# A change to a kernel

A Trainium2 kernel in raw Bass. Each change is traced through the code before it is run; then its result is given, and at the end why.

## The inputs

From the reference program:

~~~python
kernel_name = 'mk_early_fusion_embed_d1_tok_img768_r4_56ce98'
~~~

The reference program's inputs, by name, type and shape:

~~~text
x: float32 [8, 3, 96, 96]
x_txt: int32 [8, 128]
mask_BS_i1_0: int32 [8, 128]
L0_tok_conv_w: float32 [192, 3, 16, 16]
L0_tok_conv_b: float32 [192]
L0_tok_pos_table: float32 [1024, 192]
L0_txt_emb_word: float32 [8000, 192]
L0_txt_emb_pos: float32 [1024, 192]
L0_txt_emb_ln_s: float32 [192]
L0_txt_emb_ln_b: float32 [192]
L0_txt_Wq: float32 [4, 192, 192]
L0_txt_bq: float32 [4, 192]
L0_txt_Wk: float32 [4, 192, 192]
L0_txt_bk: float32 [4, 192]
L0_txt_Wv: float32 [4, 192, 192]
L0_txt_bv: float32 [4, 192]
L0_txt_Wo: float32 [4, 192, 192]
L0_txt_bo: float32 [4, 192]
L0_txt_ln1_s: float32 [4, 192]
L0_txt_ln1_b: float32 [4, 192]
L0_txt_W1: float32 [4, 192, 768]
L0_txt_b1: float32 [4, 768]
L0_txt_W2: float32 [4, 768, 192]
L0_txt_b2: float32 [4, 192]
L0_txt_ln2_s: float32 [4, 192]
L0_txt_ln2_b: float32 [4, 192]
L0_attn_w_q: float32 [192, 192]
L0_attn_w_k: float32 [192, 192]
L0_attn_w_v: float32 [192, 192]
L0_attn_w_o: float32 [192, 192]
L0_attn_b_o: float32 [192]
L0_ffn_in_weight: float32 [768, 192]
L0_ffn_in_bias: float32 [768]
L0_ffn_out_weight: float32 [768, 192]
~~~

## The kernel

This version passes the check below. Parts that the changes do not touch are left out, as marked.

~~~python
from contextlib import ExitStack
import numpy as np
import concourse.bass as bass
from concourse import mybir
F32 = mybir.dt.float32
F32R = mybir.dt.float32r
I32 = mybir.dt.int32
U32 = mybir.dt.uint32
ALU = mybir.AluOpType
ACT = mybir.ActivationFunctionType
AX_X = mybir.AxisListType.X
B, T, D, H, HD, L, FF = 8, 128, 192, 12, 16, 4, 768
IMG_SIDE, PATCH, CH = 96, 16, 3
NI = (IMG_SIDE // PATCH) ** 2
N = NI + T
NH = N // 2
KT, KD = 2, 96
PT = 2 * N
RUN = N // 4
R, PADH = 4, 32
QKP = H * PADH
FC = FF // 128
# ... lines 23 to 26 left out
STEPS = L * PAIRS
# ... lines 28 to 38 left out
JR, JC = 3, 6
JT = 8
def program(nc, a_, out):
    ctx = ExitStack()
    with ctx:
        def sb(name, shape, dt=F32):
            return ctx.enter_context(nc.sbuf_tensor(name, shape, dt))
        def sem(name):
            return ctx.enter_context(nc.semaphore(name))
        def sems(name, n):
            return [sem(f"{name}{i}") for i in range(n)]
        ident = sb("ident", [128, 128])
        ones_row = sb("ones_row", [1, 128])
        neg_half = sb("neg_half", [128, 3])
        eps = sb("eps", [128, 2, 3])
        table = sb("table", [1, 1])
        tick = sb("tick", [128, 1])
        sel = sb("sel", [128, 2])
# ... lines 57 to 63 stand in the diff
        ln2 = sb("ln2", [128, 2, D])
        jwqkv = sb("jwqkv", [KD, KT, 3 * D])
        jwqv = sb("jwqv", [KD, KT, H, 2, HD])
        jwo = sb("jwo", [KD + 1, KT, D])
        jw1 = sb("jw1", [KD + 1, KT, FF])
        jw2 = sb("jw2", [128, FC, D])
# ... lines 70 to 93 left out
        hT = sb("hT", [KD + 1, KT, 2 * T])
# ... lines 95 to 106 left out
        rden = sb("rden", [128, TS, R])
        att = sb("att", [128, 2, D])
        aT = sb("aT", [KD + 1, KT, 2 * T])
        z1 = sb("z1", [128, 2, D])
# ... lines 111 to 119 stand in the diff
        ve = [sb(f"ve{i}", [128, 2]) for i in range(2)]
        rs = [sb(f"rs{i}", [128, 2]) for i in range(2)]
        xst = sb("xst", [128, 3, 6])
        xmv = sb("xmv", [128, 3, 2])
# ... lines 124 to 126 left out
        xT = sb("xT", [KD, KT, 2, N])
# ... lines 128 to 135 left out
        jaT = sb("jaT", [KD + 1, KT, PT])
# ... lines 137 to 142 left out
        jx1T = sb("jx1T", [KD + 1, KT, PT])
        jf = sb("jf", [128, FC, PT])
        jout = sb("jout", [128, 3, D])
        TILES = ((0, 128, 0), (1, 128, T + IP), (2, IP, T))
        banks_s = ctx.enter_context(nc.psum_tensor("banks_s", [128, 4, 512], F32))
        banks_m = ctx.enter_context(nc.psum_tensor("banks_m", [128, 4, 512], F32))
        bank = [banks_s[:, i, :] for i in range(4)] + [banks_m[:, i, :] for i in range(4)]
        TXT = bank[4:8]
        def last_qk_at(s):
            return TXT[3] if isinstance(s, int) and s == 0 else TXT[2]
        def score_bank(i):
            return bank[(0, 1, 2, 3, 2, 3)[i]]
        def turned_bank(i):
# ... lines 156 to 163 stand in the diff
        def words_in(q):
            return bank[7][:, 0:2 * D]
        def image_in(q):
            return bank[(6, 4, 3)[q]][0:IP, 0:D]
        LAST = PAIRS - 1
        GROUPS = ((slice(0, T), TILES[0:1]), (slice(T, PT), TILES[1:3]))
        LAST_UP = (((6, 0, 4), (7, 4, 2)), ((3, 0, 2), (0, 2, 2), (5, 4, 2)))
        s_ids, s_embtab, s_conv = (sem(f"s_{n}_loaded") for n in ("ids", "embtab", "conv"))
        s_mask = sems("s_mask_loaded", 2)
        s_jw = sem("s_joint_weights_loaded")
        s_words = sems("s_words_loaded", PAIRS)
        dma_w = {n: sem(f"s_dma_{n}") for n in ("wqk", "wv", "wo", "ln1", "w1", "w2", "ln2")}
        ok_w = {n: sem(f"s_ok_{n}") for n in ("wqk", "wv", "wo", "ln1", "w1", "w2", "ln2")}
        s_sel = sem("s_head_selectors")
        s_ident, s_vset, s_pset = sem("s_ident"), sem("s_vector_constants"), sem("s_pool_constants")
        s_ids_step, s_rows = sem("s_ids_step"), sem("s_rows_ready")
        s_e = sems("s_embedding_step", 4)
        s_img_ps = sems("s_img_psum", 2)
        s_evar, s_erstd = sem("s_evar"), sem("s_erstd")
        s_mask0, s_band, s_mask_ok = sem("s_mask0"), sem("s_band"), sem("s_mask_ready")
        s_img = [sem(f"s_img_ready{i}") for i in range(2)]
        s_hid = sem("s_hid_ready")
        s_pair_in, s_hT_ps, s_hT = sem("s_pair_in"), sem("s_hT_psum"), sem("s_hT")
        s_qk_ps = sem("s_qk_psum")
        s_qk8, s_q4, s_k4 = sem("s_first_queries_and_keys"), sem("s_last_queries"), sem("s_last_keys")
# ... lines 189 to 192 left out
        s_v_ps, s_va = sem("s_v_psum"), sem("s_va")
        s_score, s_masked, s_max, s_centred, s_prob, s_pT_ps, s_pT, s_pv = (sem(f"s_{n}") for n in (
# ... lines 195 to 197 left out
        s_ot, s_ob = sem("s_weighed_copied"), sem("s_weighed_turned_back")
        def both(s, n):
            return 2 * s + n + 1
        s_norm = sems("s_norm", 3)
        s_att, s_aT_ps, s_aT, s_wo_ps = sem("s_att"), sem("s_aT_psum"), sem("s_aT"), sem("s_wo_psum")
        s_z = sems("s_z", 2)
# ... lines 204 to 210 stand in the diff
        j_score, j_max, j_prob_s, j_pT_ps, j_pT, j_pv = (sem(f"j_{n}") for n in ("score", "max", "prob", "pT_ps", "pT", "pv"))
        j_pT_dve = sem("j_pT_by_vector")
        def nth(b, i):
# ... lines 214 to 219 left out
        j_ot, j_ob, j_rden, j_att, j_aT_ps, j_aT, j_wo_ps = (sem(f"j_{n}") for n in ("ot", "ob", "rden", "att", "aT_ps", "aT", "wo_ps"))
        def third(q, t):
            return 3 * q + t + 1
        j_z, j_st, j_mv, j_ve, j_rs, j_n = (sem(f"j_{n}") for n in ("z", "stats", "mean_var", "var_eps", "rstd", "norm"))
        j_x1T_ps, j_x1T, j_up, j_gelu, j_down, j_out = (sem(f"j_{n}") for n in ("x1T_ps", "x1T", "up", "gelu", "down", "out"))
        block = ctx.enter_context(nc.Block())
        @block.sync
        def _(sp):
            sp.dma_start(ids[:], a_["ids"]).then_inc(s_ids, 16)
            sp.dma_start(emb_pos[:], a_["emb_pos"]).then_inc(s_embtab, 16)
# ... lines 230 to 242 stand in the diff
                        for lo, n, at in ((0, H, 0), (H + 8, 4, D), (H, 8, D + 64)):
                            sp.dma_start(wqk[rows_, k, at:at + n * HD].rearrange("p (n d) -> p n d", n=n), once[:, lo:lo + n, 0, :]).then_inc(dma_w[name], 16)
                elif name in ("ln1", "ln2"):
                    src = a_[name][bass.ds(l, 1)].rearrange("o a d -> (o a) d").partition_broadcast(128)
                    sp.dma_start({"ln1": ln1, "ln2": ln2}[name][:], src).then_inc(dma_w[name], 16)
# ... lines 248 to 255 stand in the diff
                sp.wait_ge(dma_w[name], (l + 1) * landings[name])
                sp.sem_inc(ok_w[name], PAIRS)
            sp.dma_start(key_mask[:, 0:2, :], a_["mask"][0:2].partition_broadcast(128)).then_inc(s_mask[0], 16)
            load("wqk", 0)
            load("wv", 0)
            sp.dma_start(key_mask[:, 2:B, :], a_["mask"][2:B].partition_broadcast(128)).then_inc(s_mask[1], 16)
            sp.dma_start(patches, a_["patches"].rearrange("(c p) t -> p c t", p=128)).then_inc(s_conv, 16)
            sp.dma_start(conv_w, a_["conv_w"].rearrange("(c p) t -> p c t", p=128)).then_inc(s_conv, 16)
            sp.dma_start(conv_b[:], a_["conv_b"]).then_inc(s_conv, 16)
            sp.dma_start(img_pos[:], a_["img_pos"]).then_inc(s_conv, 16)
            loaded("wqk", 0)
            loaded("wv", 0)
            for name, _ in weights[2:]:
                load(name, 0)
            for name, _ in weights[2:]:
                loaded(name, 0)
            sp.dma_start(jwqkv[:], a_["jwqkv"]).then_inc(s_jw, 16)
            for dst, name in ((jwo, "jwo"), (jw1, "jw1")):
                for rows_ in (slice(0, KD), slice(KD, KD + 1)):
                    sp.dma_start(dst[rows_], a_[name][rows_]).then_inc(s_jw, 16)
            sp.dma_start(jw2[:], a_["jw2"].rearrange("(c p) d -> p c d", p=128)).then_inc(s_jw, 16)
            for k in range(KT):
                for c, lo in ((0, 0), (1, 2 * D)):
                    sp.dma_start(jwqv[:, k, :, c, :], a_["jwqkv"][:, k, lo:lo + D].rearrange("p (h d) -> p h d", h=H)).then_inc(s_jw, 16)
            with sp.Fori(1, L) as l:
                for name, last_use in weights:
                    sp.wait_ge(last_use, PAIRS * each.get(name, 1) * l + before.get(name, 0))
                    load(name, l)
                    loaded(name, l)
            for q in range(PAIRS):
                for u in range(2):
                    sp.wait_ge(j_out, third(q, u))
                    sp.dma_start(out[2 * q + u, NI:N], jout[:, u, :]).then_inc(s_stored, 16)
                sp.wait_ge(j_out, third(q, 2))
                for u in range(2):
                    sp.dma_start(out[2 * q + u, 0:NI], jout[u * NI:(u + 1) * NI, 2, :]).then_inc(s_stored, 16)
            sp.wait_ge(s_stored, 64 * PAIRS)
        @block.gpsimd
        def _(pool):
# ... lines 295 to 300 left out
            def e_rstd_of(p):
                pool.wait_ge(s_e[2], p + 1)
                g.tensor_scalar(e_var[:, 2 * p:2 * p + 2], e_mv[:, 2 * p:2 * p + 2, 1], EPS_TXT, None, ALU.add).then_inc(s_evar, 1)
                pool.wait_ge(s_evar, p + 1)
                g.tensor_tensor(e_rstd[:, 2 * p:2 * p + 2], e_var[:, 2 * p:2 * p + 2], neg_half[:, 0:2], ALU.pow).then_inc(s_erstd, 1)
            def stage(s):
                pool.wait_ge(s_hid, s + 1)
                if not isinstance(s, int) or s > 1:
                    pool.wait_ge(s_hT_ps, s)
                g.tensor_copy(pair_in[:], hid[:, bass.ds(s, 1), :, :].rearrange("p o u d -> p (o u) d")).then_inc(s_pair_in, 1)
            def rstd(which, done):
                pool.wait_ge(s_mv[which], done)
                g.tensor_tensor(ve[which][:], mv[which][:, :, 1], eps[:, 0, 0:2], ALU.add).then_inc(s_ve[which], 1)
                pool.wait_ge(s_ve[which], done)
                g.tensor_tensor(rs[which][:], ve[which][:], neg_half[:, 0:2], ALU.pow).then_inc(s_rs[which], 1)
            def centre_steps(s, lo, hi):
                for i in range(lo, hi):
                    pool.wait_ge(s_max, group(s, i))
                    m = mx[:, i, :].unsqueeze(2).to_broadcast([128, R, T])
                    g.tensor_tensor(ps[i][:], ps[i][:], m, ALU.subtract).then_inc(s_centred, 1)
            def with_bias(y):
# ... lines 322 to 328 stand in the diff
                    e_rstd_of(2)
                if not first:
                    rstd(0, s)
# ... lines 332 to 334 left out
                if second:
                    e_rstd_of(3)
                if not first and not second:
                    rstd(1, s - 1)
                if not last and (not isinstance(s, int) or s + 2 < STEPS):
# ... lines 340 to 366 left out
            def x_rstd(n):
                pool.wait_ge(x_mv, n + 1)
                g.tensor_tensor(xve[:], xmv[:, :, 1], eps[:, 1, :], ALU.add).then_inc(x_ve, 1)
                pool.wait_ge(x_ve, n + 1)
                g.tensor_tensor(xrs[:], xve[:], neg_half[:], ALU.pow).then_inc(x_rs, 1)
            def j_rstd(q, tiles=slice(0, 3), n=None):
                n = q + 1 if n is None else n
                pool.wait_ge(j_mv, n)
                g.tensor_tensor(jve[:, tiles], jmv[:, tiles, 1], eps[:, 1, tiles], ALU.add).then_inc(j_ve, 1)
# ... lines 376 to 387 left out
            j_rstd(2)
            j_rstd(LAST, slice(0, 1), LAST + 1)
            j_rstd(LAST, slice(1, 3), LAST + 2)
# ... lines 391 to 396 stand in the diff
                    act.wait_ge(s_score, scored(s - 1, 0))
                a.activation(q8[:], TXT[2][:, 0:2 * T].rearrange("p (u t) -> p u t", u=2), ACT.Copy)
                for j in range(2):
                    i = a.activation(k8[:, :, j, :], TXT[2][:, 2 * T:4 * T].rearrange("p (u t) -> p u t", u=2), ACT.Copy, scale=sel[:, j:j + 1])
                i.then_inc(s_qk8, 1)
            def last_queries(s, first):
                act.wait_ge(s_qk_ps, half_qk(s, 1))
                if not first:
                    act.wait_ge(s_score, scored(s - 1, 1))
                a.activation(q4[:], last_qk_at(s)[0:64, 0:2 * T].rearrange("p (u t) -> p u t", u=2), ACT.Copy).then_inc(s_q4, 1)
            def values(s, first):
                act.wait_ge(s_v_ps, s + 1)
                if not first:
                    act.wait_ge(s_pv, both(s - 1, 1))
                a.activation(va[:, :, :, 0:HD], TXT[1][:, 0:2 * D].rearrange("p (u h d) -> p u h d", u=2, h=H), ACT.Copy).then_inc(s_va, 1)
            def weighed_out(y, first):
                for n, (lo, hi) in enumerate(((0, 4), (4, TS))):
# ... lines 414 to 416 left out
                    a.activation(ot[:, lo:hi, :], weighed[:, lo * T:hi * T].rearrange("p (i t) -> p i t", t=T), ACT.Copy).then_inc(s_ot, 1)
            def transposed_attention(y, first):
                act.wait_ge(s_aT_ps, y + 1)
                if not first:
# ... lines 421 to 430 stand in the diff
            def prob_T(s, i, first):
                act.wait_ge(s_pT_ps, group(s, i))
                if not first:
                    act.wait_ge(s_pv, both(s - 1, 1))
                a.activation(pT[i][:].rearrange("p r t -> p (r t)"), turned_bank(i), ACT.Copy).then_inc(s_pT, 1)
            def step(s, first, second=False, last=False):
                if not first:
                    weighed_out(s - 1, second)
# ... lines 439 to 441 left out
                if not first:
                    transposed_attention(s - 1, second)
                prob_T(s, 0, first)
                prob_T(s, 1, first)
                prob(s, 2)
# ... lines 447 to 454 stand in the diff
                if not last:
                    first_queries_and_keys(s + 1, False)
                prob(s, 4)
                if not last:
                    last_queries(s + 1, False)
                prob(s, 5)
                if not first:
                    gelu(s - 1, 0, second)
# ... lines 463 to 469 left out
            act.wait_ge(s_z[1], 1)
            a.activation(table[:], ones_row[0:1, 0:1], ACT.Exp)
            def masks_of_layers(layers):
                rest = mask[:].rearrange("p (l q) u t -> p l (q u) t", l=L)[:, layers]
                a.activation(rest, mask0[:].unsqueeze(1).to_broadcast([128, layers.stop - layers.start, B, T]), ACT.Copy).then_inc(s_mask_ok, 1)
            def masks_of_steps(lo, hi):
# ... lines 476 to 481 stand in the diff
            step(0, True)
            step(1, False, second=True)
            with act.Fori(2, STEPS - 1) as s:
                step(s, False)
            step(STEPS - 1, False, last=True)
            weighed_out(STEPS - 1, False)
            def j_queries_and_values(n, half, at):
# ... lines 489 to 492 left out
                a.activation(jqv[n % 2].rearrange("p u (t c) -> p u t c", c=H)[:, :, :, JC * half:JC * half + JC],
                             bank[at][:, 0:JR * N].rearrange("p (u t c) -> p u t c", u=2, c=JC), ACT.Copy).then_inc(j_qv, 1)
            def j_keys(n, half, at):
# ... lines 496 to 498 left out
                a.activation(jk[n % 2].rearrange("p u (t c) -> p u t c", c=H)[:, :, :, JC * half:JC * half + JC],
                             bank[at][:, 0:JR * N].rearrange("p (u t c) -> p u t c", u=2, c=JC), ACT.Copy, scale=-SCALE).then_inc(j_k, 1)
            def j_values(n, third_, at):
# ... lines 502 to 504 left out
                to = jva[n % 2][:].rearrange("p u k l r d -> p (u k l) r d")[:, 4 * third_:4 * third_ + 4, :, 0:HD]
                a.activation(to, bank[at][0:NH, :].rearrange("p (i r d) -> p i r d", i=4, r=R)[:, :, :, HD:STRIP], ACT.Copy).then_inc(j_va, 1)
# ... lines 507 to 515 left out
            def j_prob_T(b, *tiles):
                if b:
                    act.wait_ge(j_pv, b)
                for i in tiles:
                    act.wait_ge(j_pT_ps, nth(b, i))
                    r, half = i % 4, i // 4
                    to = jpT[:, :, JR * r:JR * r + JR, half * NH:(half + 1) * NH].rearrange("p k l t -> p l k t")
                    a.activation(to, bank[r][0:NH, 0:JR * N].rearrange("p (l k t) -> p l k t", l=JR, k=2), ACT.Copy).then_inc(j_pT, 1)
            def j_weighed(b):
# ... lines 525 to 528 left out
                src = bank[0 if b == B - 1 else 4][:, 0:JR * N].rearrange("p (l t) -> p l t", l=JR)
                a.activation(jot[:, :, T + u * NI:T + (u + 1) * NI], src[:, :, 0:NI], ACT.Copy)
                a.activation(jot[:, :, u * (T + IP):u * (T + IP) + T], src[:, :, NI:N], ACT.Copy).then_inc(j_ot, 1)
            def j_transposed_attention(q):
# ... lines 533 to 535 left out
                a.activation(jaT[0:KD], banks_m[0:KD, 0:2, 0:PT], ACT.Copy).then_inc(j_aT, 1)
            def j_last_transposed_attention(g):
                cols, at = GROUPS[g][0], (4, 3)[g]
# ... lines 539 to 541 left out
                a.activation(jaT[0:KD, :, cols], bank[at][0:KD, 0:2 * n].rearrange("p (k t) -> p k t", k=KT), ACT.Copy).then_inc(j_aT, 1)
            def j_last_gelu(g, i):
                cols = GROUPS[g][0]
                at, c, n = LAST_UP[g][i]
# ... lines 546 to 548 left out
                a.activation(jf[:, c:c + n, cols], bank[at][:, 0:n * w].rearrange("p (m t) -> p m t", m=n), ACT.Gelu).then_inc(j_gelu, 1)
            def j_gelu_of(q, i):
# ... lines 551 to 554 left out
                a.activation(jf[:, JR * c:JR * c + JR, half * N:(half + 1) * N], bank[UP_IN[i]][:, 0:JR * N].rearrange("p (m t) -> p m t", m=JR),
                             ACT.Gelu).then_inc(j_gelu, 1)
# ... lines 557 to 641 left out
        def _(dve):
            v = nc.vector
            v.memset(ones_row[:], 1.0).then_inc(s_z[1], 1)
            v.memset(tick[:], 0.0)
            dve.wait_ge(s_ids, 16)
            v.tensor_scalar(ids_low[:], ids[:], 0, VOCAB, ALU.is_lt, ALU.mult).then_inc(s_ids_step, 1)
            dve.wait_ge(s_ids_step, 1)
            v.tensor_tensor(ids_up[:], ids[:], ids_low[:], ALU.add).then_inc(s_ids_step, 1)
            dve.wait_ge(s_ids_step, 2)
            v.tensor_scalar(rows[:], ids_up[:], VOCAB - 1, 0, ALU.min, ALU.max).then_inc(s_rows, 1)
            v.memset(va[:, :, :, HD:VA], 1.0)
            v.memset(va[:, :, :, VA:STRIP], 0.0)
            for t_ in jva:
                v.memset(t_[:, :, :, :, :, HD:VA], 1.0)
# ... lines 656 to 662 stand in the diff
                two = slice(2 * p, 2 * p + 2)
                dve.wait_ge(s_words[p], 32)
                v.tensor_tensor(words[:, two, :], words[:, two, :], emb_pos[:].unsqueeze(1).to_broadcast([T, 2, D]), ALU.add).then_inc(s_e[0], 1)
                dve.wait_ge(s_e[0], p + 1)
# ... lines 667 to 673 left out
            def embed_norm(p):
                dve.wait_ge(s_e[2], p + 1)
                for b in (2 * p, 2 * p + 1):
                    i = v.scalar_tensor_tensor(words[:, b, :], words[:, b, :], e_mv[:, b, 0:1], emb_ln[:, 0, :], ALU.subtract, ALU.mult)
# ... lines 678 to 680 left out
                for b in (2 * p, 2 * p + 1):
                    i = v.scalar_tensor_tensor(hid[:, p, b % 2, :], words[:, b, :], e_rstd[:, b:b + 1], emb_ln[:, 1, :], ALU.mult, ALU.add)
                i.then_inc(s_hid, 1)
            def mask_of(part, lo, hi):
                dve.wait_ge(s_mask[part], 16)
                v.tensor_scalar(mask0[:, lo:hi, :], key_mask[:, lo:hi, :], 0, MASKED, ALU.is_le, ALU.mult).then_inc(s_mask0, 1)
            mask_of(0, 0, 2)
# ... lines 688 to 698 stand in the diff
                    dve.wait_ge(s_score, scored(s - 1, 1))
                v.tensor_tensor(k4[:], last_qk_at(s)[64:128, 0:2 * T].rearrange("p (u t) -> p u t", u=2).unsqueeze(2).to_broadcast([64, 2, 2, T]),
                                sel[64:128, :].unsqueeze(1).unsqueeze(3).to_broadcast([64, 2, 2, T]), ALU.mult).then_inc(s_k4, 1)
            def mask_and_max(s, i, first):
# ... lines 703 to 705 left out
                m = mask[:, bass.ds(s, 1), :, :].rearrange("p o u t -> p (o u) t").unsqueeze(2).to_broadcast([128, 2, 2, T])
                v.tensor_tensor(ps[i][:].rearrange("p (u j) t -> p u j t", u=2), score_bank(i).rearrange("p (u j t) -> p u j t", u=2, j=2),
                                m, ALU.add).then_inc(s_masked, 1)
                dve.wait_ge(s_masked, group(s, i))
                v.tensor_reduce(mx[:, i, :], ps[i][:], AX_X, ALU.max).then_inc(s_max, 1)
            def padded_keys(s):
                dve.wait_ge(s_max, group(s, TS - 1))
                v.tensor_scalar(pad_sum[:], mx[:], 0.5 * MASKED, float(PADKEYS), ALU.is_lt, ALU.mult).then_inc(s_norm[0], 1)
            def normalise(s, first):
# ... lines 715 to 717 left out
                v.tensor_tensor(den[:], o[:, :, :, HD], pad_sum[:], ALU.add).then_inc(s_norm[1], 1)
# ... lines 719 to 728 left out
            def residual(w, y, ps_, other):
                v.tensor_tensor((z1, z2)[w][:], ps_[:, 0:2 * D].rearrange("p (u d) -> p u d", u=2), other, ALU.add).then_inc(s_z[w], 1)
            def stats(w, y):
                dve.wait_ge(s_z[w], y + 1 + w)
# ... lines 733 to 740 left out
            def centred_and_scaled(w, y, ln):
                z, n_ = (z1, z2)[w], (n1, n2)[w]
                dve.wait_ge(s_mv[w], y + 1)
                dve.wait_ge(ok_w[("ln1", "ln2")[w]], y + 1)
                for u in range(2):
                    i = v.scalar_tensor_tensor(n_[:, u, :], z[:, u, :], mv[w][:, u, 0:1], ln[:, 0, :], ALU.subtract, ALU.mult)
                i.then_inc(s_scl[w], 1)
            def divided_and_shifted(w, y, ln, dst, done):
                n_ = (n1, n2)[w]
                dve.wait_ge(s_scl[w], y + 1)
                dve.wait_ge(s_rs[w], y + 1)
                for u in range(2):
                    i = v.scalar_tensor_tensor(dst(u), n_[:, u, :], rs[w][:, u:u + 1], ln[:, 1, :], ALU.mult, ALU.add)
                i.then_inc(done, 1)
            def first_sum(y):
                dve.wait_ge(s_wo_ps, y + 1)
                residual(0, y, TXT[3], hid[:, bass.ds(y, 1), :, :].rearrange("p o u d -> p (o u) d"))
                stats(0, y)
            def first_norm(y, first):
                centred_and_scaled(0, y, ln1)
# ... lines 761 to 772 stand in the diff
                residual(1, y, down_at(y), h1b[:])
            def second_norm(y):
                centred_and_scaled(1, y, ln2)
                divided_and_shifted(1, y, ln2, lambda u: hid[:, bass.ds(y + PAIRS, 1), u, :].rearrange("p o d -> p (o d)"), s_hid)
            def image_sum(c):
                dve.wait_ge(s_img_ps[c], 1)
                v.tensor_tensor(img[:, 2 * c:2 * c + 2, :], TXT[IMG_AT[c]][0:IP, 0:2 * D].rearrange("p (c d) -> p c d", c=2),
                                img_pos[:].unsqueeze(1).to_broadcast([IP, 2, D]), ALU.add).then_inc(s_img[c], 1)
            def step(s, first, second=False, last=False):
                mask_and_max(s, 0, first)
                mask_and_max(s, 1, first)
                if not first:
                    normalise(s - 1, second)
                mask_and_max(s, 2, first)
                mask_and_max(s, 3, first)
                if first:
                    embed_sum(2)
# ... lines 790 to 799 stand in the diff
                if not first and not second:
                    second_sum(s - 2)
                    stats(1, s - 2)
# ... lines 803 to 805 left out
                if second:
                    embed_sum(3)
                    image_sum(0)
                if not last:
# ... lines 810 to 812 left out
                if second:
# ... lines 814 to 818 left out
            def x_stats(n):
                dve.wait_ge(s_hid, STEPS + n + 1)
# ... lines 821 to 828 left out
            def x_apply(n):
# ... lines 830 to 833 left out
                for t, rows_, _ in TILES:
                    i = v.tensor_scalar(xn[0:rows_, t, :], joint_in(n, t), xmv[0:rows_, t, 0:1], xrs[0:rows_, t:t + 1], ALU.subtract, ALU.mult)
                i.then_inc(x_n, 1)
            def xT_copy(n, at):
# ... lines 838 to 840 left out
                src = (banks_s if at < 4 else banks_m)[0:KD, at % 4:at % 4 + 2, :]
                v.tensor_copy(xT[:, :, :, 0:NI], src[:, :, T:T + IP].rearrange("p k (u t) -> p k u t", u=2))
                for u in range(2):
                    i = v.tensor_copy(xT[:, :, u, NI:N], src[:, :, u * (T + IP):u * (T + IP) + T])
                i.then_inc(x_T, 1)
# ... lines 846 to 852 stand in the diff
            last_keys(0, True)
            mask_of(1, 2, B)
            dve.wait_ge(s_mask_ok, 1)
            step(0, True)
            dve.wait_ge(s_mask_ok, 2)
            step(1, False, second=True)
# ... lines 859 to 861 left out
            step(STEPS - 1, False, last=True)
# ... lines 863 to 869 left out
            def j_prob_T(b, *tiles):
                dve.wait_ge(j_pv, b)
                for i in tiles:
                    dve.wait_ge(j_pT_ps, nth(b, i))
                    r, half = i % 4, i // 4
                    to = jpT[:, :, JR * r:JR * r + JR, half * NH:(half + 1) * NH].rearrange("p k l t -> p l k t")
                    v.tensor_copy(to, bank[r][0:NH, 0:JR * N].rearrange("p (l k t) -> p l k t", l=JR, k=2)).then_inc(j_pT_dve, 1)
            def j_normalise(q, t):
                rows_ = TILES[t][1]
                dve.wait_ge(j_ob, third(q, t))
                at = (4, 5, 6)[t] if q < LAST else (5, 1, 2)[t]
# ... lines 881 to 885 left out
                v.tensor_tensor(jatt[0:rows_, t, :].rearrange("p (r l d) -> p l r d", r=R, l=JR), o[:, :, :, 0:HD],
                                jrden[0:rows_, t].unsqueeze(3).to_broadcast([rows_, JR, R, HD]), ALU.mult).then_inc(j_att, 1)
# ... lines 888 to 906 left out
            def j_first_sum_of_image(q):
# ... lines 908 to 910 left out
                v.tensor_tensor(jz[q % 2][0:IP, 2, :], bank[6][0:IP, 0:D], img[:, q, :], ALU.add).then_inc(j_z, 1)
                j_stats(q, TILES, q + 1)
            def j_last_first_sum(g):
                dve.wait_ge(j_wo_ps, 2 * LAST + g + 1)
                if g == 0:
                    dve.wait_ge(j_out, third(LAST - 2, 2))
                    dve.wait_ge(j_n, LAST - 1)
                    v.tensor_tensor(jz[LAST % 2][:, 0, :], bank[4][:, 0:D], hid[:, STEPS + LAST, 0, :], ALU.add).then_inc(j_z, 1)
                else:
                    v.tensor_tensor(jz[LAST % 2][:, 1, :], bank[4][:, 0:D], hid[:, STEPS + LAST, 1, :], ALU.add)
                    v.tensor_tensor(jz[LAST % 2][0:IP, 2, :], bank[4][0:IP, D:2 * D], img[:, LAST, :], ALU.add).then_inc(j_z, 1)
# ... lines 922 to 930 left out
            def j_last_x1T_copy(g):
                cols, at = GROUPS[g][0], (5, 2)[g]
# ... lines 933 to 936 left out
                v.tensor_copy(jx1T[0:KD, :, cols], bank[at][0:KD, 0:2 * n].rearrange("p (k t) -> p k t", k=KT)).then_inc(j_x1T, 1)
            def j_last_sum(t):
                rows_, at = TILES[t][1], (1, 2, 4)[t]
                dve.wait_ge(j_down, 2 * LAST + t + 1)
                dve.wait_ge(s_stored, 64 * LAST)
                v.tensor_tensor(jout[0:rows_, t, :], bank[at][0:rows_, 0:D], jz[LAST % 2][0:rows_, t, :], ALU.add).then_inc(j_out, 1)
# ... lines 943 to 950 left out
            def j_x1T_copy(q):
# ... lines 952 to 954 left out
                v.tensor_copy(jx1T[0:KD], banks_m[0:KD, 2:4, 0:PT]).then_inc(j_x1T, 1)
            def j_sum_words(z):
# ... lines 957 to 959 left out
                v.tensor_tensor(jout[:, 0:2, :], words_in(z).rearrange("p (u d) -> p u d", u=2), jz[z % 2][:, 0:2, :], ALU.add).then_inc(j_out, 2)
            def j_sum_image(z):
                dve.wait_ge(j_down, 2 * z + 2)
                v.tensor_tensor(jout[0:IP, 2, :], image_in(z), jz[z % 2][0:IP, 2, :], ALU.add).then_inc(j_out, 1)
# ... lines 964 to 1035 left out
        def _(pe):
# ... lines 1037 to 1052 left out
            def transposed(src, dst, n, done):
                for k in range(KT):
                    for u in range(2):
                        i = t.transpose(dst[0:KD, (2 * k + u) * n:(2 * k + u + 1) * n], src[:, u, k * KD:(k + 1) * KD], ident[0:n, 0:n])
                i.then_inc(done, 1)
            def kdim(k):
                return KD + k
            def project_in(s):
                if isinstance(s, int) and s == 0:
                    pe.wait_ge(s_hid, 1)
                else:
                    pe.wait_ge(s_pair_in, s)
                    pe.wait_ge(s_q4, s)
                    pe.wait_ge(s_k4, s)
                transposed(hid[:, 0] if isinstance(s, int) and s == 0 else pair_in, TXT[2], T, s_hT_ps)
            def project_qk8(s):
                pe.wait_ge(s_hT, s + 1)
                pe.wait_ge(ok_w["wqk"], s + 1)
# ... lines 1071 to 1074 left out
                i.then_inc(s_qk_ps, 1)
            def project_qk4(s):
# ... lines 1077 to 1080 left out
                i.then_inc(s_qk_ps, 1)
            def project_v(s, older=True):
                pe.wait_ge(ok_w["wv"], s + 1)
                if older:
                    pe.wait_ge(s_gelu[1], s - 1)
# ... lines 1086 to 1089 left out
                i.then_inc(s_v_ps, 1)
            def score(s, g, first):
# ... lines 1092 to 1095 left out
                else:
                    pe.wait_ge(s_q4, s + 1)
                    pe.wait_ge(s_k4, s + 1)
# ... lines 1099 to 1106 left out
            def transpose_probs(s, i):
# ... lines 1108 to 1110 left out
                for r in range(R):
                    m = t.transpose(turned_bank(i)[:, r * T:(r + 1) * T], ps[i][:, r, :], ident[:])
                m.then_inc(s_pT_ps, 1)
            def weigh(y):
                pe.wait_ge(s_va, y + 1)
                pe.wait_ge(s_pT, group(y, TS - 1))
                if isinstance(y, int) and y == 0:
# ... lines 1118 to 1123 stand in the diff
                for i in range(TS):
                    for r in range(R):
                        u, h = head_of(i, r)
                        m = t.matmul(weighed[STRIP * r:STRIP * r + STRIP, i * T:(i + 1) * T], va[:, u, h, :], pT[i][:, r, :], start=True, stop=True)
                    if i in (3, TS - 1):
                        m.then_inc(s_pv, 1)
            def turn_back(y):
                for n in range(TS):
                    if n in (0, 4):
                        pe.wait_ge(s_ot, both(y, n // 4))
                    m = t.transpose(weighed[:, n * T:(n + 1) * T], ot[:, n, :], ident[:])
                m.then_inc(s_ob, 1)
            def transpose_attention(y, last=False):
                pe.wait_ge(s_att, y + 1)
                if not last:
                    pe.wait_ge(s_va, y + 2)
                else:
                    pe.wait_ge(s_gelu[1], y)
                transposed(att, TXT[1], T, s_aT_ps)
            def project_out(y):
                pe.wait_ge(s_aT, y + 1)
                pe.wait_ge(ok_w["wo"], y + 1)
                for u in range(2):
                    for k in range(KT):
                        i = t.matmul(TXT[3][:, u * D:(u + 1) * D], aT[0:kdim(k), k, u * T:(u + 1) * T], wo[0:kdim(k), k, :],
                                     start=(k == 0), stop=(k == 1))
# ... lines 1150 to 1169 stand in the diff
                    for c in range(3):
                        pe.wait_ge(s_gelu[c], y + 1)
                    pe.wait_ge(ok_w["w2"], y + 1)
                for c in range(FC):
                    i = t.matmul(down_at(y)[:, u * D:(u + 1) * D], f[:, c, u * T:(u + 1) * T], w2[:, c, :], start=(c == 0), stop=(c == FC - 1))
                if u == 1:
                    i.then_inc(s_down, 1)
            def step(s, first=False, second=False, last=False):
                y = None if first else s - 1
                z = None if first or second else s - 2
# ... lines 1180 to 1203 left out
                if z is not None:
                    mlp_down(z, 1)
                if second:
# ... lines 1207 to 1212 left out
                    embed_patches(3)
                if y is not None:
                    mlp_in(y)
# ... lines 1216 to 1230 stand in the diff
            project_qk4(0)
            step(0, first=True)
            step(1, second=True)
            with pe.Fori(2, STEPS - 1) as s:
                step(s)
            step(STEPS - 1, last=True)
            def in_transposed(src, at):
                for k in range(KT):
                    for t, rows_, lo in TILES:
                        i = t_.transpose(bank[at + k][0:KD, lo:lo + rows_], src[0:rows_, t, k * KD:(k + 1) * KD], ident[0:rows_, 0:rows_])
                return i
            t_ = t
            def j_inputs(n, at):
                pe.wait_ge(x_n, n + 1)
                in_transposed(xn, at).then_inc(x_T_ps, 1)
            def j_project(n, half, at, keys):
# ... lines 1247 to 1255 left out
                i.then_inc(j_k_ps if keys else j_qv_ps, 1)
            def j_turn_values(n, third_, at):
                pe.wait_ge(j_qv, 2 * n + 2)
                for i in range(4):
                    u, kl = (4 * third_ + i) // JC, (4 * third_ + i) % JC
                    lo = (kl % JR) * N + (kl // JR) * NH
# ... lines 1262 to 1288 left out
            def j_weigh(b):
# ... lines 1290 to 1294 left out
                at = 0 if b == B - 1 else 4
# ... lines 1296 to 1301 left out
            def j_turn_back(q, t, at):
                _, rows_, lo = TILES[t]
# ... lines 1304 to 1315 left out
            def j_project_image(q):
                _, rows_, lo = TILES[2]
# ... lines 1318 to 1331 left out
            def j_mlp_down(q, t):
                _, rows_, lo = TILES[t]
                if t == 0:
                    pe.wait_ge(j_gelu, 4 * q + 4)
                to = words_in(q)[:, t * D:(t + 1) * D] if t < 2 else image_in(q)
# ... lines 1337 to 1340 left out
            def last_transposed(src, g, at):
                n = GROUPS[g][0].stop - GROUPS[g][0].start
                for k in range(KT):
                    for t, rows_, lo in GROUPS[g][1]:
                        lo = k * n + lo - GROUPS[g][0].start
# ... lines 1346 to 1362 left out
            def j_last_up(g, i):
                cols = GROUPS[g][0]
                w = cols.stop - cols.start
                at, c, n = LAST_UP[g][i]
# ... lines 1367 to 1372 left out
            def j_last_down(t):
                _, rows_, lo = TILES[t]
# ... lines 1375 to 1392 left out
            pe.wait_ge(s_gelu[2], STEPS - 1)
# ... lines 1394 to 1398 left out
            j_transpose_probs(0, 0, 1)
            pe.wait_ge(x_T, 2)
            mlp_in(STEPS - 1)
# ... lines 1402 to 1410 stand in the diff
            j_transpose_probs(0, 6, 7)
            pe.wait_ge(j_qv, 4)
            j_project(1, 0, 4, True)
# ... lines 1414 to 1416 left out
            pe.wait_ge(s_z[1], STEPS)
# ... lines 1418 to 1422 left out
            j_turn_values(1, 1, 6)
            j_transpose_probs(1, 2)
            pe.wait_ge(j_va, third(1, 0))
# ... lines 1426 to 1432 stand in the diff
            j_inputs(2, 4)
            for u in range(2):
                mlp_down(STEPS - 1, u)
            j_transpose_probs(1, 4, 5, 6, 7)
            def j_even(p):
# ... lines 1438 to 1454 left out
                if p == 1:
                    pe.wait_ge(s_z[1], STEPS + 1)
# ... lines 1457 to 1543 left out
def kernel(**inputs):
# ... lines 1545 to 1547 left out
    def tiles(w, bias=None):
# ... lines 1549 to 1559 left out
    at = np.searchsorted(np.arange(1 / 32, 1, 1 / 32, dtype=np.float32), np.arange(0, 1 - 1e-6, 1 / side, dtype=np.float32), side="right")
# ... lines 1561 to 1573 left out
        "wqkv": np.stack([np.concatenate([tiles(heads(txt("Wq")[l]), heads(txt("bq")[l])), tiles(heads(txt("Wk")[l]), heads(txt("bk")[l])),
                                          tiles(txt("Wv")[l], txt("bv")[l])], 2) for l in range(L)]),
        "wo": np.stack([tiles(txt("Wo")[l], txt("bo")[l]) for l in range(L)]),
        "w1": np.stack([tiles(txt("W1")[l], txt("b1")[l]) for l in range(L)]),
# ... lines 1578 to 1593 left out
~~~

## The check

Each version is built for the chip and then run in the instruction-level simulator with its race detector on. The run must end, and the outputs must be finite and agree with the reference within bounds. A version can fail by a data race, a semaphore race, a deadlock, NaN or inf, wrong values, a read of memory that it has not written, or a refusal by the build. The simulator fills memory that was never written with NaN and refuses most reads of bytes that still belong to an earlier tile.

## Change 1, to the kernel above

~~~diff
--- before.py
+++ after.py
@@ -57,7 +57,8 @@
         wqk = sb("wqk", [KD + 1, KT, 2 * D])
         wv = sb("wv", [KD + 1, KT, D])
         wo = sb("wo", [KD + 1, KT, D])
-        w1 = sb("w1", [KD + 1, KT, FF])
+        w1 = sb("w1", [128, FF + FF // 2])
+        b1 = sb("b1", [128, FC])
         w2 = sb("w2", [128, FC, D])
         b2 = sb("b2", [128, D])
         ln1 = sb("ln1", [128, 2, D])
@@ -111,9 +112,9 @@
         z2 = sb("z2", [128, 2, D])
         n1 = sb("n1", [128, 2, D])
         n2 = sb("n2", [128, 2, D])
-        h1 = sb("h1", [128, 2, D])
+        h1 = sb("h1", [128, 2, 256])
         h1b = sb("h1b", [128, 2, D])
-        h1T = sb("h1T", [KD + 1, KT, 2 * T])
+        h1T = sb("h1T", [128, 2, 2 * T])
         f = sb("f", [128, FC, 2 * T])
         st = [sb(f"st{i}", [128, 2, 6]) for i in range(2)]
         mv = [sb(f"mv{i}", [128, 2, 2]) for i in range(2)]
@@ -156,8 +157,16 @@
             return bank[i % 2]
         weighed = banks_m[:, 2:4, :].rearrange("p b c -> p (b c)")
         IMG_AT = (0, 3)
-        def up_at(y, c):
-            return TXT[2] if c == 2 and isinstance(y, int) and y == STEPS - 1 else TXT[(3, 1, 0)[c]]
+        def alone(y):
+            return isinstance(y, int) and y == STEPS - 1
+        def up_at(y, m):
+            if alone(y):
+                return TXT[(3, 1, 2)[m // 2]][:, m % 2 * 2 * T:m % 2 * 2 * T + 2 * T]
+            at = (0, 2) if m >= 4 else (3, 1)
+            lo = (0, 2 * T)[m in (2, 3, 5)]
+            return TXT[at[m % 2]][:, lo:lo + 2 * T]
+        def gelu_of(y, c):
+            return ((0, 1), (2, 3), (4, 5))[c] if alone(y) else ((0, 2), (1, 3), (4, 5))[c]
         def down_at(y):
             return TXT[2] if isinstance(y, int) and y >= STEPS - 2 else TXT[0]
         UP_IN = (5, 6, 7, 4)
@@ -204,7 +213,7 @@
         s_st, s_mv, s_ve, s_rs = sems("s_stats", 2), sems("s_mean_var", 2), sems("s_var_eps", 2), sems("s_rstd", 2)
         s_scl = sems("s_scaled", 2)
         s_h1, s_h1b, s_h1T_ps, s_h1T = sem("s_h1"), sem("s_h1_with_bias"), sem("s_h1T_psum"), sem("s_h1T")
-        s_up, s_gelu, s_down = sems("s_up_psum", 3), sems("s_gelu", 3), sem("s_down_psum")
+        s_up, s_gelu, s_down = sems("s_up_psum", 2), sems("s_gelu", 3), sem("s_down_psum")
         s_stored = sem("s_result_stored")
         x_st, x_mv, x_ve, x_rs, x_n, x_T_ps, x_T = (sem(f"x_{n}") for n in ("stats", "mean_var", "var_eps", "rstd", "norm", "T_ps", "T"))
         j_qv_ps, j_qv, j_k_ps, j_k, j_v_ps, j_va = (sem(f"j_{n}") for n in ("qv_ps", "qv", "k_ps", "k", "v_ps", "values"))
@@ -230,13 +239,21 @@
             sp.dma_start(emb_ln[:], a_["emb_ln"].partition_broadcast(T)).then_inc(s_embtab, 16)
             sp.dma_start(ident[:], a_["ident"]).then_inc(s_ident, 16)
             sp.dma_start(low_rows[:], a_["low_rows"]).then_inc(s_ident, 16)
-            weights = (("wqk", s_qk_ps), ("wv", s_v_ps), ("wo", s_wo_ps), ("ln1", s_h1b), ("w1", s_up[2]), ("w2", s_z[1]), ("ln2", s_hid))
+            weights = (("wqk", s_qk_ps), ("wv", s_v_ps), ("wo", s_wo_ps), ("ln1", s_h1b), ("w1", s_gelu[2]), ("w2", s_z[1]), ("ln2", s_hid))
             before = {"ln2": PAIRS, "w2": 1}
             each = {"wqk": 2}
-            landings = {"wqk": 144, "wv": 32, "wo": 32, "ln1": 32, "w1": 32, "w2": 16, "ln2": 16}
+            landings = {"wqk": 144, "wv": 32, "wo": 32, "ln1": 32, "w1": 80, "w2": 16, "ln2": 16}
             def load(name, l):
                 if name == "w2":
                     sp.dma_start(w2[:], a_["w2"][bass.ds(l, 1)].rearrange("o (c p) d -> p (o c) d", p=128)).then_inc(dma_w[name], 16)
+                elif name == "w1":
+                    for to, rows_, k in ((0, slice(0, KD), 0), (KD, slice(0, 32), 1)):
+                        sp.dma_start(w1[to:to + rows_.stop, 0:FF], a_["w1"][bass.ds(l, 1), rows_, k, :].rearrange("o p m -> (o p) m")).then_inc(dma_w[name], 16)
+                    units = a_["w1"][bass.ds(l, 1), 32:KD, 1, :].rearrange("o p (c e m) -> (o p) c e m", e=2, m=128)
+                    for e in range(2):
+                        sp.dma_start(w1[64 * e:64 * e + 64, FF:].rearrange("p (c m) -> p c m", m=128), units[:, :, e, :]).then_inc(dma_w[name], 16)
+                    bias = a_["w1"][bass.ds(l, 1), KD:KD + 1, 1, :]
+                    sp.dma_start(b1[:], bias.rearrange("o q (c p) -> (o q p) c", p=128), allow_slow_non_contiguous=True).then_inc(dma_w[name], 16)
                 elif name == "wqk":
                     for rows_, k in ((slice(0, KD), 0), (slice(0, KD), 1), (slice(KD, KD + 1), 1)):
                         once = a_["wqkv"][bass.ds(l, 1), rows_, k, 0:2 * QKP].rearrange("o p (n c d) -> (o p) n c d", n=2 * H, c=2)
@@ -248,8 +265,8 @@
                     if name == "ln1":
                         sp.dma_start(b2[:], a_["b2"][bass.ds(l, 1), :].partition_broadcast(128).rearrange("p o d -> p (o d)")).then_inc(dma_w[name], 16)
                 else:
-                    dst = {"wv": wv, "wo": wo, "w1": w1}[name]
-                    src = {"wv": a_["wqkv"][:, :, :, 2 * QKP:2 * QKP + D], "wo": a_["wo"], "w1": a_["w1"]}[name]
+                    dst = {"wv": wv, "wo": wo}[name]
+                    src = {"wv": a_["wqkv"][:, :, :, 2 * QKP:2 * QKP + D], "wo": a_["wo"]}[name]
                     for rows_ in (slice(0, KD), slice(KD, KD + 1)):
                         sp.dma_start(dst[rows_], src[bass.ds(l, 1), rows_].rearrange("o p k d -> (o p) k d")).then_inc(dma_w[name], 16)
             def loaded(name, l):
@@ -322,7 +339,7 @@
                 pool.wait_ge(s_h1, y + 1)
                 pool.wait_ge(ok_w["ln1"], y + 1)
                 pool.wait_ge(s_z[1], y + 1)
-                g.tensor_tensor(h1b[:], h1[:], b2[:].unsqueeze(1).to_broadcast([128, 2, D]), ALU.add).then_inc(s_h1b, 1)
+                g.tensor_tensor(h1b[:], h1[:, :, 0:D], b2[:].unsqueeze(1).to_broadcast([128, 2, D]), ALU.add).then_inc(s_h1b, 1)
             def step(s, first=False, second=False, last=False):
                 centre_steps(s, 0, 4)
                 if first:
@@ -391,6 +408,16 @@
         @block.scalar
         def _(act):
             a = nc.scalar
+            def hT_copy(s, first):
+                act.wait_ge(s_hT_ps, s + 1)
+                if not first:
+                    act.wait_ge(s_v_ps, s)
+                a.activation(hT[0:KD, :, :], TXT[2][0:KD, :].rearrange("p (k t) -> p k t", k=KT), ACT.Copy).then_inc(s_hT, 1)
+            def h1T_copy(y, first):
+                act.wait_ge(s_h1T_ps, y + 1)
+                if not first:
+                    act.wait_ge(s_up[1], y)
+                a.activation(h1T[:], TXT[1].rearrange("p (k t) -> p k t", k=2), ACT.Copy).then_inc(s_h1T, 1)
             def first_queries_and_keys(s, first):
                 act.wait_ge(s_qk_ps, half_qk(s, 0))
                 if not first:
@@ -421,10 +448,12 @@
                     act.wait_ge(s_wo_ps, y)
                 a.activation(aT[0:KD, :, :], TXT[1][0:KD, :].rearrange("p (k t) -> p k t", k=KT), ACT.Copy).then_inc(s_aT, 1)
             def gelu(y, c, first=False):
-                act.wait_ge(s_up[c], y + 1)
+                act.wait_ge(s_up[c // 2], y + 1 + (alone(y) and c == 1))
                 if c == 0 and not first:
                     act.wait_ge(s_down, y)
-                a.activation(f[:, 2 * c:2 * c + 2, :], up_at(y, c).rearrange("p (c t) -> p c t", c=2), ACT.Gelu).then_inc(s_gelu[c], 1)
+                for m in gelu_of(y, c):
+                    i = a.activation(f[:, m, :], up_at(y, m), ACT.Gelu, bias=b1[:, m:m + 1])
+                i.then_inc(s_gelu[c], 1)
             def prob(s, i):
                 act.wait_ge(s_centred, group(s, i))
                 a.activation(ps[i][:], ps[i][:], ACT.Exp, scale=SCALE).then_inc(s_prob, 1)
@@ -447,8 +476,12 @@
                 prob(s, 3)
                 if second:
                     masks_of_layers(slice(1, L))
+                if not last:
+                    hT_copy(s + 1, False)
                 prob_T(s, 2, first)
                 prob_T(s, 3, first)
+                if not first:
+                    h1T_copy(s - 1, second)
                 if first:
                     act.wait_ge(s_band, 4)
                     masks_of_steps(1, PAIRS)
@@ -476,6 +509,7 @@
                 a.activation(mask[:, lo:hi], mask0[:, 2 * lo:2 * hi, :].rearrange("p (q u) t -> p q u t", u=2), ACT.Copy).then_inc(s_mask_ok, 1)
             act.wait_ge(s_band, 2)
             masks_of_steps(0, 1)
+            hT_copy(0, True)
             act.wait_ge(s_sel, 1)
             first_queries_and_keys(0, True)
             last_queries(0, True)
@@ -656,7 +690,7 @@
                 v.memset(t_[:, :, :, :, :, VA:STRIP], 0.0)
             v.memset(xmv[:], 1.0)
             v.memset(jmv[:], 1.0)
-            for t_ in (hT, aT, h1T, jaT, jx1T):
+            for t_ in (hT, aT, jaT, jx1T):
                 i = v.memset(t_[KD:KD + 1, :, :], 1.0)
             i.then_inc(s_vset, 1)
             def embed_sum(p):
@@ -688,11 +722,6 @@
             dve.wait_ge(s_embtab, 32)
             embed_sum(0)
             embed_norm(0)
-            def hT_copy(s, first):
-                dve.wait_ge(s_hT_ps, s + 1)
-                if not first:
-                    dve.wait_ge(s_v_ps, s)
-                v.tensor_copy(hT[0:KD, :, :], TXT[2][0:KD, :].rearrange("p (k t) -> p k t", k=KT)).then_inc(s_hT, 1)
             def last_keys(s, first):
                 dve.wait_ge(s_qk_ps, half_qk(s, 1))
                 if not first:
@@ -761,12 +790,17 @@
                 if not first:
                     dve.wait_ge(s_h1T_ps, y)
                     dve.wait_ge(s_h1b, y)
-                divided_and_shifted(0, y, ln1, lambda u: h1[:, u, :], s_h1)
+                dve.wait_ge(s_scl[0], y + 1)
+                dve.wait_ge(s_rs[0], y + 1)
+                for lo, hi, at in ((0, D, 0), (128, D, D)):
+                    for u in range(2):
+                        i = v.scalar_tensor_tensor(h1[:, u, at:at + hi - lo], n1[:, u, lo:hi], rs[0][:, u:u + 1], ln1[:, 1, lo:hi], ALU.mult, ALU.add)
+                i.then_inc(s_h1, 1)
             def h1T_copy(y, first):
                 dve.wait_ge(s_h1T_ps, y + 1)
                 if not first:
-                    dve.wait_ge(s_up[2], y)
-                v.tensor_copy(h1T[0:KD, :, :], TXT[1][0:KD, :].rearrange("p (k t) -> p k t", k=KT)).then_inc(s_h1T, 1)
+                    dve.wait_ge(s_up[1], y)
+                v.tensor_copy(h1T[:], TXT[1].rearrange("p (k t) -> p k t", k=2)).then_inc(s_h1T, 1)
             def second_sum(y):
                 dve.wait_ge(s_down, y + 1)
                 dve.wait_ge(s_h1b, y + 1)
@@ -790,10 +824,6 @@
                 else:
                     first_sum(s - 1)
                     first_norm(s - 1, second)
-                if not last:
-                    hT_copy(s + 1, False)
-                if not first:
-                    h1T_copy(s - 1, second)
                 mask_and_max(s, 4, first)
                 mask_and_max(s, 5, first)
                 padded_keys(s)
@@ -846,7 +876,6 @@
             dve.wait_ge(s_ident, 32)
             v.tensor_scalar(sel[:, 0:1], low_rows[:], 1.0, None, ALU.add)
             v.tensor_scalar(sel[:, 1:2], low_rows[:], -1.0, None, ALU.mult).then_inc(s_sel, 1)
-            hT_copy(0, True)
             embed_sum(1)
             embed_norm(1)
             dve.wait_ge(s_sel, 1)
@@ -1118,6 +1147,7 @@
                     pe.wait_ge(s_img[1], 1)
                 else:
                     pe.wait_ge(s_gelu[0], y)
+                    pe.wait_ge(s_gelu[2], y)
                 if not isinstance(y, int) or y < STEPS - 1:
                     pe.wait_ge(s_q4, y + 2)
                     pe.wait_ge(s_k4, y + 2)
@@ -1150,20 +1180,41 @@
                 i.then_inc(s_wo_ps, 1)
             def mlp_in(y):
                 pe.wait_ge(s_h1, y + 1)
-                transposed(h1, TXT[1], T, s_h1T_ps)
-            def mlp_up(y, c):
+                for k in range(2):
+                    for u in range(2):
+                        i = t.transpose(TXT[1][:, (2 * k + u) * T:(2 * k + u + 1) * T], h1[:, u, k * 128:(k + 1) * 128], ident[:])
+                i.then_inc(s_h1T_ps, 1)
+            def up_first_rows(y, c, keys=True):
                 if c == 0:
                     pe.wait_ge(s_h1T, y + 1)
                     pe.wait_ge(ok_w["w1"], y + 1)
-                if c == 2 and isinstance(y, int) and y == 0:
-                    pe.wait_ge(s_img[0], 1)
+                else:
+                    if isinstance(y, int) and y == 0:
+                        pe.wait_ge(s_img[0], 1)
+                    else:
+                        pe.wait_ge(s_z[1], y + 1)
+                    if keys:
+                        pe.wait_ge(s_q4, y + 3)
+                        pe.wait_ge(s_k4, y + 3)
+                for m in ((0, 1, 2, 3), (4, 5))[c]:
+                    t.matmul(up_at(y, m), w1[:, m * 128:(m + 1) * 128], h1T[:, 0, :], start=(m not in (2, 3)), stop=False)
+            def up_alone(y, c):
+                if c == 0:
+                    pe.wait_ge(s_h1T, y + 1)
+                    pe.wait_ge(ok_w["w1"], y + 1)
                 elif c == 2:
                     pe.wait_ge(s_z[1], y + 1)
-                for q in range(2):
-                    m = 2 * c + q
-                    for k in range(KT):
-                        i = t.matmul(up_at(y, c)[:, q * 2 * T:(q + 1) * 2 * T], w1[0:kdim(k), k, m * 128:(m + 1) * 128],
-                                     h1T[0:kdim(k), k, :], start=(k == 0), stop=(k == 1))
+                for m in (2 * c, 2 * c + 1):
+                    rows_ = slice(64 * (m % 2), 64 * (m % 2) + 64)
+                    lo = FF + m // 2 * 128
+                    t.matmul(up_at(y, m), w1[:, m * 128:(m + 1) * 128], h1T[:, 0, :], start=(m % 2 == 0), stop=False)
+                    i = t.matmul(up_at(y, m), w1[rows_, lo:lo + 128], h1T[rows_, 1, :], start=False, stop=(m % 2 == 1))
+                i.then_inc(s_up[c // 2], 1)
+            def up_last_rows(y, c):
+                for m in ((0, 1, 2, 3), (4, 5))[c]:
+                    rows_ = slice(64 * (m % 2), 64 * (m % 2) + 64)
+                    lo = FF + m // 2 * 128
+                    i = t.matmul(up_at(y, m), w1[rows_, lo:lo + 128], h1T[rows_, 1, :], start=False, stop=(m >= 2))
                 i.then_inc(s_up[c], 1)
             def mlp_down(y, u):
                 if u == 0:
@@ -1216,15 +1267,16 @@
                 if not last:
                     project_qk8(s + 1)
                 if y is not None:
-                    mlp_up(y, 0)
+                    up_first_rows(y, 0)
                 if not last:
                     project_qk4(s + 1)
+                if y is not None:
+                    up_last_rows(y, 0)
                 transpose_probs(s, 4)
-                if y is not None:
-                    mlp_up(y, 1)
                 transpose_probs(s, 5)
                 if y is not None:
-                    mlp_up(y, 2)
+                    up_first_rows(y, 1, not last)
+                    up_last_rows(y, 1)
             project_in(0)
             keep_busy(7, TXT[0])
             project_qk8(0)
@@ -1402,9 +1454,9 @@
             j_transpose_probs(0, 2)
             j_project(1, 0, 4, False)
             j_transpose_probs(0, 3)
-            mlp_up(STEPS - 1, 0)
+            up_alone(STEPS - 1, 0)
             j_scores(0, 1)
-            mlp_up(STEPS - 1, 1)
+            up_alone(STEPS - 1, 1)
             j_transpose_probs(0, 4, 5)
             pe.wait_ge(j_qv, 3)
             j_project(1, 1, 4, False)
@@ -1426,7 +1478,7 @@
             j_turn_values(1, 2, 4)
             j_transpose_probs(1, 3)
             pe.wait_ge(j_va, third(1, 1))
-            mlp_up(STEPS - 1, 2)
+            up_alone(STEPS - 1, 2)
             j_scores(1, 1)
             pe.wait_ge(j_va, third(1, 2))
             pe.wait_ge(s_gelu[1], STEPS)
~~~

### Trace

1. Hunks in order.
   - `w1` becomes [128, 1152], and `b1` [128, 6] is new.
   - `h1` widens to 256 columns. `h1T` becomes [128, 2, 256].
   - `alone`, `up_at(y, m)` and `gelu_of` remap the up banks.
   - `s_up` drops from three semaphores to two.
   - The `w1` reload waits on `s_gelu[2]`, with landings 80. The `w1` DMAs are rewritten.
   - Pool reads `h1[:, :, 0:D]`.
   - `hT_copy` and the in-loop `h1T_copy` move to ScalarE. Gelu gains `bias=b1[:, m:m+1]`.
   - The `h1T` ones row is dropped.
   - VectorE writes `h1` in four pieces and loses the copies.
   - `weigh` gains a wait on `s_gelu[2]`.
   - `mlp_in` and the up matmuls are rewritten, and the step order and epilogue calls change.

2. Weight layout.
   - k=0 rows 0..95 go to partitions 0..95. k=1 rows 0..31 go to 96..127. Together these are input units 0..127.
   - k=1 rows 32..95 are units 128..191. `units` splits 768 as c=3, e=2, m=128, and chunk 2c+e lands at partitions 64e..64e+63, column FF+128c.
   - The matmul for chunk m reads `slice(64 * (m % 2), ...)` at `FF + m // 2 * 128`. For m=5 that is partitions 64..127 at FF+256, where c=2, e=1 was put. It agrees.
   - The bias is row KD of k=1, the row the old `kdim(1)=97` used. `b1[p, c]` takes bias[128c+p], and `b1[:, m:m+1]` is the [128, 1] operand ScalarE accepts.
   - DMAs: 2+2+1=5, times 16 is 80. All are counted by `landings`.
   - The `b1` source steps 128 elements in its last dim. That is slow but is flagged by `allow_slow_non_contiguous`; merging `(o q p)` merges size-1 dims only.

3. Does the moving operand match? `for lo, hi, at in ((0, D, 0), (128, D, D))` writes columns 0..191, and then 192..255 as a copy of 128..191. Transposing columns 128..255 gives units 128..191 on partitions 0..63 and again on 64..127. `h1T[rows_, 1, :]` therefore has the right rows for both row tiles, and `lhsT` and `rhs` start at the same partition. All 128 rows are written, so nothing unwritten is read. The increment sits on the last of four VectorE instructions in a FIFO queue, and the WAR waits on `s_h1T_ps` and `s_h1b` stay.

4. Banks in an ordinary step: m0 and m2 in TXT[3], halves 0 and 1; m1 and m3 in TXT[1]; m4 in TXT[0], low half; m5 in TXT[2], high half.
   - Could `first_mm` wreck an open group? m0 starts TXT[3] and clears its bits. m2, without a start, finds its columns clear and overwrites. The last rows then add to both. The Trainium skill's PSUM page describes this idiom for disjoint columns. TXT[1] is the same.
   - Between first and last rows stands `project_qk4(s + 1)`, which writes `last_qk_at`: TXT[2] for any s+1 ≥ 1. No interference.
   - m4 and m5 each start their own bank.

5. Can two row tiles hit one bank at once? In `up_last_rows` even chunks (rows 0..63) use TXT[3] or TXT[0], and odd ones (rows 64..127) use TXT[1] or TXT[2]. Concurrent tiles never share a bank. In `up_alone` both chunks share a bank, but a full 128-row matmul for the odd chunk stands between the two half-row ones and needs both row groups. Closed.

6. m5 in TXT[2] is new. Who else uses that bank?
   - The last earlier readers are the `q8`, `k8`, `q4` and `k4` copies of step s+1. With y=s-1, `pe.wait_ge(s_q4, y + 3)` is s+2 copies, so step s+1 is included. `s_k4` is the same, and `q8`/`k8` precede `q4` on ScalarE.
   - In the last step `keys` is False and no projection follows. The weighed data there were consumed before `s_h1`.
   - The next writer is `weigh(s)`, whose `weighed` covers TXT[2:4]. It waits `s_gelu[2] >= s`, which is gelu(s-1, 2). `project_in` for s+2 writes TXT[2] too. Its place in the PE step is in omitted lines, though the attention chain precedes the printed `mlp_in`.
   - `weigh(0)` takes the other branch and has no earlier gelu to wait for.
   - `down_at(STEPS-2)` is TXT[2], and `mlp_down` waits all three gelus first. The epilogue's `pe.wait_ge(s_gelu[2], STEPS - 1)` covers the rest.

7. TXT[1] and TXT[3]: gelu c=0 reads m0 and m2 (TXT[3]) and c=1 reads m1 and m3 (TXT[1]). `weigh` waits `s_gelu[0]` and `project_v` waits `s_gelu[1]`, so each waits for the right bank. TXT[1] is written by the up matmuls earlier than before, but only after `s_h1T`, so the `h1T` copy is done. m4 in TXT[0] waits `s_z[1] >= y+1`. With the initial increment from the ones memset, that is the sum of y-1.

8. Semaphore counts.
   - Normal y gives one increment to each of `s_up[0]` and `s_up[1]`. After STEPS-1 of them, `up_alone` adds two to `s_up[0]` (c=0, 1) and one to `s_up[1]`.
   - Gelu waits are STEPS and STEPS+1 on `s_up[0]`, and STEPS on `s_up[1]`. All are met.
   - `h1T_copy` waits `s_up[1] >= y`. The last up matmul of y-1 is m5, after every read of `h1T`; matmuls complete in program order.

9. Is `s_h1T` a race, with ScalarE and VectorE both incrementing? The VectorE definition remains, and its call is in omitted lines, presumably for STEPS-1. It waits `s_up[1] >= STEPS-1`, which follows the PE's use of the ScalarE copy for STEPS-2. The increments are ordered. `s_hT` is now incremented by ScalarE only.

10. Deadlock from the moved copies.
    - ScalarE, step s: `hT_copy(s+1)` stands after `prob(s, 3)` and needs `project_in(s+1)`. That needs step s's queries and keys plus `pair_in`, none produced later on ScalarE.
    - `h1T_copy(s-1)` needs `s_h1`. VectorE makes it in `first_norm`, before `mask_and_max(s, 4)`, and ScalarE needs that only at `prob(s, 4)`, afterwards.
    - At the start `hT_copy(0, True)` follows the mask copy, whose `mask_of(0, 0, 2)` precedes `embed_sum(0)` on VectorE.
    - PE waits for `s_k4` at c=1. `last_keys(s+1)` waits the query projection and scores, which are already issued.
    - The new `weigh(s)` wait needs gelu(s-1, 2) before ScalarE's `weighed_out(s)`. gelu(s-1, 0) ends step s in print; the c=2 call is in omitted lines.

11. Weight reuse: `w1` and `b1` reload after `s_gelu[2] >= PAIRS*l`. gelu 2 depends on m5, the final reader of `w1`. ScalarE is FIFO, so `b1` reads of earlier gelus have ended if c=2 is issued last. `ok_w["w1"]` reaches gelu through the PE's wait and `s_up`. The SP order of loads gains no cycle.

12. Space: `w1` falls from 6144 to 4608 bytes per partition, `b1` adds 24, `h1` adds 512 and `h1T` is equal. The total shrinks. Whether an unseen joint view aliases one of these buffers is not shown.

13. Weighing: data layout, accumulation flags, row tiles and counts all close. The riskiest access is m5 in TXT[2], closed by the `s_q4`/`s_k4` waits before it and `pe.wait_ge(s_gelu[2], y)` after it. What remains rests on omitted call order. The forecast is a pass.

Verdict before the run: it passes the check (chance of passing: 77 in 100).

### Result

The version failed with a data race.

~~~text
PsumBankConflict: PSUM bank conflict (core 0): PE WRITE(banks_m) and the earlier PE WRITE(banks_m) both use PSUM bank 7, partitions 0-31, and nothing orders them: the earlier instruction is PE instruction #2237 and engine PE is only synchronized with PE instructions through #2175. PSUM collision: two Tensor Engine matmuls from different row tiles (stationary operands at SBUF partitions 0 and 64, tiling mode 64x128) write the same PSUM bank quadrant (partitions 0-127 and 0-127) without ordering. The PE array runs different row tiles of one tiling mode concurrently; on trn2 this is NRT error 1004 (PSUM_COLLISION) at 4 or more fp32 columns per matmul and silently wrong sums at 1-2 columns.
Prior Instruction I-3461 :  PE Matmult out=[dt.float32@banks_m_set+1536:[[2048, 128], [1, 256]]] in=[dt.float32@h1T_set+256:[[512, 64], [1, 256]], dt.float32@w1_set+768:[[1152, 64], [1, 128]]] start_tensor_calc=False stop_tensor_calc=False tile_size=(64, 128) tile_position=(0, 0) 
Current Instruction I-3463 :  PE Matmult out=[dt.float32@banks_m_set+1792:[[2048, 128], [1, 256]]] in=[dt.float32@h1T_set+33024:[[512, 64], [1, 256]], dt.float32@w1_set+74496:[[1152, 64], [1, 128]]] start_tensor_calc=False stop_tensor_calc=True tile_size=(64, 128) tile_position=(64, 0)  update:S[s_up_psum0]++1
~~~

## Trying a fix

Step 5 closed this pair wrongly. The earlier instruction, I-3461, writes banks_m+1536 from h1T+256 and w1+768: `up_alone` chunk 0 on partitions 0..63, bank 7, low half. The current one, I-3463, writes +1792 from h1T+33024 = 64*512+256 and w1+74496 = 64*1152+768: chunk 1 on partitions 64..127, same bank, high half. The full-row matmul between them carries no semaphore, and PE has waited only through #2175, short of #2237. The change's `rows_ = slice(64 * (m % 2), ...)` in `up_alone` set this off, since `up_at` puts both chunks of each `c` in one bank; c=1 and c=2 repeat it. `up_last_rows` keeps row tiles in separate banks. A repair can order the even half-row matmul before the odd one by completion, which leaves banks, gelu pairs and counts alone.

~~~diff
--- before.py
+++ after.py
@@ -215,4 +215,5 @@
         s_h1, s_h1b, s_h1T_ps, s_h1T = sem("s_h1"), sem("s_h1_with_bias"), sem("s_h1T_psum"), sem("s_h1T")
         s_up, s_gelu, s_down = sems("s_up_psum", 2), sems("s_gelu", 3), sem("s_down_psum")
+        s_low_rows_done = sem("s_low_rows_done")
         s_stored = sem("s_result_stored")
         x_st, x_mv, x_ve, x_rs, x_n, x_T_ps, x_T = (sem(f"x_{n}") for n in ("stats", "mean_var", "var_eps", "rstd", "norm", "T_ps", "T"))
@@ -1209,5 +1210,9 @@
                     lo = FF + m // 2 * 128
                     t.matmul(up_at(y, m), w1[:, m * 128:(m + 1) * 128], h1T[:, 0, :], start=(m % 2 == 0), stop=False)
+                    if m % 2 == 1:
+                        pe.wait_ge(s_low_rows_done, c + 1)
                     i = t.matmul(up_at(y, m), w1[rows_, lo:lo + 128], h1T[rows_, 1, :], start=False, stop=(m % 2 == 1))
+                    if m % 2 == 0:
+                        i.then_inc(s_low_rows_done, 1)
                 i.then_inc(s_up[c // 2], 1)
             def up_last_rows(y, c):
~~~

The even half-row matmul increments on completion, and PE waits for 1, 2 and 3 at c=0, 1 and 2, called once each in that order. Every increment precedes its wait in PE order, so no deadlock follows, and the next increment comes after the wait. The new semaphore replaces the third `s_up` that the change dropped, so the total returns to the old one. The remaining risk is a later epilogue fault in omitted lines that this stop hid. Chance of passing: 85 in 100.

The patched version passed the check.

The run confirms that ordering the even half-row matmul before the odd one by completion clears the check; the patched version was not run on a chip. The patch cures the fault at all three values of `c`, though no run tested each wait alone. It gives up any overlap of the two half-row matmuls of a pair in `up_alone`. The printed up matmuls show no other place to mend.

## Why change 1 failed

The rule is on the Trainium skill's PSUM page: different row tiles may not write one bank at the same time, and software must synchronize them. Before the change `mlp_up` read `w1[0:kdim(k), k, ...]`, 96 or 97 rows from partition 0, so no chunk was split into 64-row tiles at partitions 0 and 64.

Chip harm is unclear: the check reports the missing order, and neither version was run on a chip to see whether the full-row matmul between keeps the two apart.

The trace in hindsight. Step 5 went wrong. It found the right pair and then closed it: "a full 128-row matmul for the odd chunk stands between the two half-row ones and needs both row groups." That was an assumption about the array, and the PSUM page puts the synchronization on software.

The printed code showed the gap. `up_alone` has no wait inside `for m in (2 * c, 2 * c + 1)`, and its only increment follows the loop. `up_at` for ordinary steps sends even and odd chunks to different banks, the contrast that step 5 itself recorded for `up_last_rows`.

Step 13 repeated the error by listing row tiles as closed and naming m5 in TXT[2] as the riskiest access. Step 8's use of matmul program order concerns reuse of `h1T`, not two row tiles in a bank, and the results do not touch it.

To carry over. When a change splits a contraction into row tiles, list for every bank and 32-partition quadrant the row tiles that write it. Give two different ones of one tiling mode separate banks or quadrants, or see that a wait on the completion of the first, or an explicit drain, orders them. The checker did not take a full-row matmul issued between them as such an order.
